# Masked attention pooling of keys, scored by a two-layer PReLU network

A Trainium2 kernel in raw Bass, and a series of changes to it. Each change is traced through the code, then its result is given.

The kernel walks 128 tiles of 16 batch rows in a software pipeline whose steps `run_steps` emits for every engine, with eight key slots and a lag of five tiles between scoring and pooling. For each tile the tensor engine transposes the keys and multiplies them by per-row weights that gpsimd builds from `qT`; the scalar engine adds `bias`, the vector engine applies the PReLU, and a second matmul gathers the scores of four tiles (a group) in `scoreP`. The vector and scalar engines turn a group's scores into masked softmax weights. These pass through `probs_dram` to reach the key layout `probs_k`, from which gpsimd forms `pool_w` for the pooling matmuls. Dependencies between engines and DMA queues, and most of those between instructions of one engine, are carried by counting semaphores, and many buffers have two halves.

## The reference

~~~python
import numpy as np
import jax
import jax.numpy as jnp
def _softmax(x, axis=-1):
    return jax.nn.softmax(x, axis=axis)
def _gelu(x):
    return jax.nn.gelu(x, approximate=True)
def _silu(x):
    return jax.nn.silu(x)
def _sigmoid(x):
    return jax.nn.sigmoid(x)
def _layernorm(x, axis=-1, eps=1e-05):
    m = jnp.mean(x, axis=axis, keepdims=True)
    v = jnp.var(x, axis=axis, keepdims=True)
    return (x - m) / jnp.sqrt(v + eps)
def _scatter_add(tgt, idx, src, axis=0):
    return tgt.at[idx].add(src)
def _segment_sum(src, seg, n):
    return jax.ops.segment_sum(src, seg, n)
kernel_name = 'mk_rec_standalone_d1_rec_r8_ef249e'
def setup_inputs(seed: int=0):
    np.random.seed(seed)
    _w = jnp.asarray
    def _rec_inputs():
        import jax
        import jax.numpy as jnp
        _rk = jax.random.key(seed)
        r_q = -9.80646e-05 + 1.00041 * jax.random.normal(jax.random.fold_in(_rk, 1), (2048, 128), jnp.float32)
        r_k = -9.97791e-05 + 0.999858 * jax.random.normal(jax.random.fold_in(_rk, 2), (2048, 200, 128), jnp.float32)
        r_mask = jax.random.randint(jax.random.fold_in(_rk, 3), (2048, 200), 0, 2, jnp.int32)
        return (r_q, r_k, r_mask)
    r_q, r_k, r_mask = _rec_inputs()
    def _L0_rec_setup():
        import jax, jax.numpy as jnp
        import numpy as np
        B, L, D, H = (512, 200, 128, 64)
        NEG = -1000000000.0
        key = jax.random.key(seed)
        ks = jax.random.split(key, 6)
        q = jax.random.normal(ks[0], (B, D), dtype=jnp.float32)
        k = jax.random.normal(ks[1], (B, L, D), dtype=jnp.float32)
        mask = jax.random.randint(ks[2], (B, L), 0, 2, dtype=jnp.int32)
        W1 = jax.random.normal(ks[3], (4 * D, H), dtype=jnp.float32) * (1.0 / np.sqrt(4 * D))
        b1 = jnp.zeros((H,), dtype=jnp.float32)
        alpha = jnp.full((1,), 0.25, dtype=jnp.float32)
        W2 = jax.random.normal(ks[4], (H, 1), dtype=jnp.float32) * (1.0 / np.sqrt(H))
        b2 = jnp.zeros((1,), dtype=jnp.float32)
        return {'q': q, 'k': k, 'mask': mask, 'W1': W1, 'b1': b1, 'alpha': alpha, 'W2': W2, 'b2': b2}
    _L0_rec_all = _L0_rec_setup()
    _L0_rec_in = {k: v for k, v in _L0_rec_all.items() if k in ('W1', 'b1', 'alpha', 'W2', 'b2')}
    del _L0_rec_all
    return {'r_q': r_q, 'r_k': r_k, 'r_mask': r_mask, 'L0_rec_W1': _L0_rec_in['W1'], 'L0_rec_b1': _L0_rec_in['b1'], 'L0_rec_alpha': _L0_rec_in['alpha'], 'L0_rec_W2': _L0_rec_in['W2'], 'L0_rec_b2': _L0_rec_in['b2']}
def reference(r_q, r_k, r_mask, L0_rec_W1, L0_rec_b1, L0_rec_alpha, L0_rec_W2, L0_rec_b2):
    import jax
    import jax.numpy as jnp
    def _L0_rec_ref(q, k, mask, W1, b1, alpha, W2, b2):
        import jax, jax.numpy as jnp
        import numpy as np
        B, L, D, H = (512, 200, 128, 64)
        NEG = -1000000000.0
        qe = jnp.broadcast_to(q[:, None, :], k.shape)
        feat = jnp.concatenate([qe, k, qe - k, qe * k], axis=-1)
        h = feat @ W1 + b1
        h = jnp.where(h >= 0, h, alpha[0] * h)
        a = (h @ W2 + b2)[..., 0]
        a = jnp.where(mask == 0, jnp.float32(NEG), a)
        w = jax.nn.softmax(a, axis=-1)
        return jnp.einsum('bl,bld->bd', w, k)
    y = _L0_rec_ref(r_q, r_k, r_mask, L0_rec_W1, L0_rec_b1, L0_rec_alpha, L0_rec_W2, L0_rec_b2)
    return y
_drawn_inputs = setup_inputs
def setup_inputs(seed=0):
    import zlib
    import numpy as np
    out = dict(_drawn_inputs(seed))
    spreads = {'L0_rec_b1': (0.0, 0.275)}
    factors = {}
    for name, (base, spread) in spreads.items():
        noise = np.random.default_rng([zlib.crc32(name.encode()), seed]).standard_normal(out[name].shape)
        drawn = base * np.exp(spread * noise) if base else spread * noise
        out[name] = jnp.asarray(drawn.astype(out[name].dtype))
    for name, factor in factors.items():
        out[name] = (out[name] * factor).astype(out[name].dtype)
    return out
~~~

## The kernel

This version passes the check below.

~~~python
from contextlib import ExitStack
import concourse.bass as bass
from concourse import mybir
F32 = mybir.dt.float32
I32 = mybir.dt.int32
ALU = mybir.AluOpType
ACT = mybir.ActivationFunctionType
AX_X = mybir.AxisListType.X
P = 128
B, L, D, H = 2048, 200, 128, 64
SUB = 16
KP = P // SUB
J = L // KP
TILES = B // SUB
GT = 4
GB = GT * SUB
GROUPS = TILES // GT
SLOTS = 8
LAG = 5
PAIRS = SUB // 2
PHASES = 4
BATCH = 4
BATCHES = [(j, min(j + BATCH, J)) for j in range(0, J, BATCH)]
NB = len(BATCHES)
QUADS = 4
QP = P // QUADS
HALF_Q = QP // 2
NEG = -1000000000.0
POOL_CUTS = [0, 7, 13, 19, 25]
def ge(eng, sem, value):
    if not isinstance(value, int) or value > 0:
        eng.wait_ge(sem, value)
def run_steps(eng, step):
    for s in range(SLOTS):
        step(0, s)
    with eng.Fori(1, TILES // SLOTS - 1) as it:
        for s in range(SLOTS):
            step(it, s)
    for n in range(TILES - SLOTS, TILES + LAG + 1):
        step(n // SLOTS, n % SLOTS)
def tile_at(it, s, back=0):
    at = s - back
    return it * SLOTS + at, at % SLOTS, it * (SLOTS // GT) + at // GT, at % GT
def round_of(it, s, back=0):
    return it + (s - back) // SLOTS
def inside(n, least, end):
    return not isinstance(n, int) or least <= n < end
def attention_pooling(nc, r_q, r_k, r_mask, W1, b1, alpha, W2, b2, out):
    k_tiles = r_k.rearrange("(n b) (i j) d -> n (b i) (j d)", b=SUB, i=KP)
    mask_rows = r_mask.rearrange("(g s c w) l -> g c s w l", s=GT, c=QUADS, w=SUB // QUADS)
    out_rows = out.rearrange("(g s p) d -> g p s d", s=GT, p=SUB)
    probs_dram = nc.dram_tensor("probs_scratch", [2, P, L], F32, kind="Internal").ap()
    probs_tiles = probs_dram.rearrange("x (c h s w) (i j) -> x h s c (w i) j", c=QUADS, h=2, s=GT, i=KP)[:, 0]
    with ExitStack() as ctx:
        def sb(name, shape, dt=F32):
            return ctx.enter_context(nc.sbuf_tensor(name, shape, dt))
        def ps(name, shape):
            return ctx.enter_context(nc.psum_tensor(name, shape, F32))
        def sem(name):
            return ctx.enter_context(nc.semaphore(name))
        keys = sb("keys", [P, SLOTS, J * D])
        keysT = sb("keysT", [P, 2, J * P])
        weff = sb("weff", [P, 2, SUB, H])
        weff_q = sb("weff_q", [P, SUB, H])
        hidden = sb("hidden", [P, 2, PAIRS // 2, L])
        act = sb("act", [P, 2, PAIRS // 2, L])
        masks = sb("masks", [P, 2, L], I32)
        masked = sb("masked", [P, 2, L], I32)
        logits = sb("logits", [P, L])
        expd = sb("expd", [P, L])
        probs = sb("probs", [P, 2, L])
        probs_k = sb("probs_k", [P, 2, GT, J])
        pool_w = sb("pool_w", [P, 2, J, SUB])
        parts = sb("parts", [P, 2, D])
        pooled = sb("pooled", [SUB, 2, GT * D])
        neg_max = sb("neg_max", [P, 1])
        exp_sum = sb("exp_sum", [P, 1])
        inv_sum = sb("inv_sum", [P, 1])
        ident = sb("ident", [P, P])
        own_b = sb("own_b", [P, SUB])
        quad_b = sb("quad_b", [P, SUB])
        neg = sb("neg", [P, L])
        q_sb = sb("q_sb", [P, B // P, D])
        qT = sb("qT", [P, B])
        w1 = sb("w1", [P, 4, H])
        wq_f = sb("wq_f", [P, H])
        wk_f = sb("wk_f", [P, H])
        wp_f = sb("wp_f", [P, H])
        wsum = sb("wsum", [P, 2, H])
        al = sb("al", [P, 1])
        sgn2 = sb("sgn2", [P, 1])
        sgn = sb("sgn", [P, 1])
        b1c = sb("b1c", [P, 1])
        b1s = sb("b1s", [P, 1])
        b2c = sb("b2c", [P, 1])
        w2c = sb("w2c", [P, 1])
        w2win = sb("w2win", [P, 2 * HALF_Q - 2])
        bias = sb("bias", [P, B // 2])
        trP = [ps(f"trP{x}", [P, BATCH * P]) for x in range(2)]
        hP = [ps(f"hP{x}", [P, 512]) for x in range(2)]
        scoreP = ps("scoreP", [P, 512])
        partP = ps("partP", [P, 512])
        pooledP = ps("pooledP", [P, 512])
        keys_in = [sem(f"keys_in{x}") for x in range(SLOTS)]
        mask_in = [sem(f"mask_in{x}") for x in range(2)]
        params_in = sem("params_in")
        consts_done = sem("consts_done")
        consts_base = sem("consts_base")
        zeroed = sem("zeroed")
        fold = sem("fold")
        qT_trans = sem("qT_trans")
        qT_done = sem("qT_done")
        bias_mm = sem("bias_mm")
        setup_done = sem("setup_done")
        trans_done = sem("trans_done")
        keysT_done = sem("keysT_done")
        weffq_done = sem("weffq_done")
        weff_done = sem("weff_done")
        main_done = sem("main_done")
        hidden_done = sem("hidden_done")
        act_done = sem("act_done")
        score_done = sem("score_done")
        logits_read = sem("logits_read")
        mask_ready = sem("mask_ready")
        logits_masked = sem("logits_masked")
        max_done = sem("max_done")
        exp_done = sem("exp_done")
        inv_done = sem("inv_done")
        probs_done = sem("probs_done")
        probs_out = sem("probs_out")
        probs_in = [sem(f"probs_in{x}") for x in range(2 * GT)]
        poolw_done = sem("poolw_done")
        part_done = sem("part_done")
        parts_done = sem("parts_done")
        pooled_done = sem("pooled_done")
        pooled_moved = sem("pooled_moved")
        out_done = [sem(f"out_done{x}") for x in range(2)]
        PARAMS = 9 * 16
        CONSTS = 4 + QUADS + 2
        block = ctx.enter_context(nc.Block())
        @block.sync
        def _(sp):
            def load_keys(n, s):
                sp.dma_start(keys[:, s, :], k_tiles[n]).then_inc(keys_in[s], 16)
            def load_mask(g, x):
                for c in range(QUADS):
                    sp.dma_start(masks[QP * c:QP * c + HALF_Q, x, :],
                                 mask_rows[g, c]).then_inc(mask_in[x], 16)
            sp.dma_start(w1[:], W1.rearrange("(c p) h -> p c h", p=P)).then_inc(params_in, 16)
            sp.dma_start(al[:], alpha.rearrange("(a b) -> a b", b=1).broadcast_to([P, 1])).then_inc(params_in, 16)
            sp.dma_start(b2c[:], b2.rearrange("(a b) -> a b", b=1).broadcast_to([P, 1])).then_inc(params_in, 16)
            for r in range(2):
                sp.dma_start(b1c[H * r:H * r + H, :], b1.rearrange("(a b) -> a b", b=1)).then_inc(params_in, 16)
                sp.dma_start(w2c[H * r:H * r + H, :], W2).then_inc(params_in, 16)
            q_v = r_q.rearrange("(t p) d -> p t d", p=P)
            load_keys(0, 0)
            for h in range(2):
                sp.dma_start(q_sb[:, 8 * h:8 * h + 8, :], q_v[:, 8 * h:8 * h + 8, :]).then_inc(params_in, 16)
            for n in range(1, SLOTS):
                load_keys(n, n)
                if n == 2:
                    sp.wait_ge(zeroed, 1)
                    load_mask(0, 0)
                    load_mask(1, 1)
            def step(it, s):
                n = tile_at(it, s)[0]
                if s % GT == 2 and inside(n, GT, TILES - GT):
                    g, x = tile_at(it, s)[2] + 1, (s // GT + 1) % 2
                    ge(sp, mask_ready, g - 1)
                    sp.wait_ge(zeroed, 1)
                    load_mask(g, x)
                if inside(n, LAG, TILES - SLOTS + LAG):
                    ge(sp, part_done, n - LAG + 1)
                    load_keys(n - LAG + SLOTS, (s - LAG) % SLOTS)
                if (s - LAG - 1) % GT == GT - 1 and inside(n, LAG + GT, TILES + LAG + 1):
                    g, x = tile_at(it, s, LAG + 1)[2], (s - LAG - 1) % SLOTS // GT
                    ge(sp, pooled_moved, g + 1)
                    sp.dma_start(out_rows[g], pooled[:, x, :].rearrange("p (s d) -> p s d", s=GT)
                                 ).then_inc(out_done[x], 16)
            run_steps(sp, step)
            for x in range(2):
                sp.wait_ge(out_done[x], 16 * (GROUPS // 2))
        @block.gpsimd
        def _(pool):
            g_ = nc.gpsimd
            g_.memset(ident[:], 0.0).then_inc(consts_base, 1)
            g_.memset(own_b[:], 1.0).then_inc(consts_base, 1)
            g_.memset(quad_b[:], 0.0).then_inc(consts_base, 1)
            g_.memset(neg[:], NEG).then_inc(consts_done, 1)
            pool.wait_ge(consts_base, 3)
            g_.affine_select(out=ident[:], in_=ident[:], compare_op=ALU.not_equal, fill=1.0, base=0,
                             pattern=[[-1, P]], channel_multiplier=1).then_inc(consts_done, 1)
            g_.affine_select(out=own_b[:], in_=own_b[:], compare_op=ALU.is_ge, fill=0.0, base=0,
                             pattern=[[-KP, SUB]], channel_multiplier=1).then_inc(consts_base, 1)
            pool.wait_ge(consts_base, 4)
            g_.affine_select(out=own_b[:], in_=own_b[:], compare_op=ALU.is_ge, fill=0.0, base=KP - 1,
                             pattern=[[KP, SUB]], channel_multiplier=-1).then_inc(consts_done, 1)
            for c in range(QUADS):
                if c:
                    pool.wait_ge(consts_base, 4 + c)
                g_.affine_select(out=quad_b[:], in_=quad_b[:], compare_op=ALU.not_equal, fill=1.0,
                                 base=-QP * c, pattern=[[-1, SUB]], channel_multiplier=1
                                 ).then_inc(consts_base if c < QUADS - 1 else consts_done, 1)
            pool.wait_ge(setup_done, 1)
            def weights(n, x):
                if isinstance(n, int):
                    q_n = qT[:, n * SUB:(n + 1) * SUB]
                else:
                    q_n = qT[:, bass.ds(n * SUB, SUB)]
                ge(pool, weff_done, n)
                g_.tensor_tensor(weff_q[:], q_n.unsqueeze(2).broadcast_to([P, SUB, H]),
                                 wp_f[:].unsqueeze(1).broadcast_to([P, SUB, H]), ALU.mult
                                 ).then_inc(weffq_done, 1)
                ge(pool, weffq_done, n + 1)
                ge(pool, main_done, (n - 1) * PHASES)
                g_.tensor_tensor(weff[:, x, :, :], weff_q[:], wk_f[:].unsqueeze(1).broadcast_to([P, SUB, H]),
                                 ALU.add).then_inc(weff_done, 1)
            weights(0, 0)
            def step(it, s):
                n = tile_at(it, s)[0]
                if inside(n, LAG, TILES + LAG):
                    m, ms, _, sg = tile_at(it, s, LAG)
                    x = ms // GT % 2
                    pool.wait_ge(probs_in[GT * x + sg], (round_of(it, s, LAG) + 1) * 16)
                    ge(pool, part_done, m - 1)
                    g_.tensor_tensor(pool_w[:, ms % 2, :, :],
                                     probs_k[:, x, sg, :].unsqueeze(2).broadcast_to([P, J, SUB]),
                                     own_b[:].unsqueeze(1).broadcast_to([P, J, SUB]), ALU.mult
                                     ).then_inc(poolw_done, 1)
                if inside(n, 0, TILES - 1):
                    weights(n + 1, (s + 1) % 2)
            run_steps(pool, step)
        @block.scalar
        def _(act_e):
            a_ = nc.scalar
            act_e.wait_ge(setup_done, 1)
            def hidden_pairs(n, s, q):
                ge(act_e, main_done, n * PHASES + q + 1)
                for k in range(2):
                    u = 2 * q + k
                    a, v = u // (PAIRS // 2), u % (PAIRS // 2)
                    if v == 0:
                        ge(act_e, act_done, 2 * n + a - 1)
                    if isinstance(n, int):
                        bias_u = bias[:, n * PAIRS + u:n * PAIRS + u + 1]
                    else:
                        bias_u = bias[:, bass.ds(n * PAIRS + u, 1)]
                    a_.activation(hidden[:, a, v, :], hP[q % 2][:, k * L:(k + 1) * L], ACT.Identity,
                                  bias=bias_u).then_inc(hidden_done, 1)
            def step(it, s):
                n = tile_at(it, s)[0]
                if inside(n, LAG + 1, TILES + LAG + 1):
                    m, ms, _, _ = tile_at(it, s, LAG + 1)
                    ge(act_e, part_done, m + 1)
                    ge(act_e, pooled_done, m - 1)
                    a_.activation(parts[:, ms % 2, :], partP[:, 0:D], ACT.Copy).then_inc(parts_done, 1)
                for q in range(PHASES):
                    scored = s % GT == 0 and inside(n, GT, TILES + 1)
                    g, x = tile_at(it, s, GT)[2], (s // GT + 1) % 2
                    if q == 2 and scored:
                        ge(act_e, poolw_done, (g - 1) * GT)
                        ge(act_e, probs_done, g + 1)
                        act_e.dma_start(probs_dram[x], probs[:, x, :]).then_inc(probs_out, 16)
                    if q == 3 and scored:
                        ge(act_e, probs_out, (g + 1) * 16)
                        for t in range(GT):
                            act_e.dma_start(probs_k[:, x, t, :], probs_tiles[x, t]
                                            ).then_inc(probs_in[GT * x + t], 16)
                    if q == 1 and scored:
                        ge(act_e, max_done, g + 1)
                        ge(act_e, probs_done, g)
                        a_.activation(expd[:], logits[:], ACT.Exp, bias=neg_max[:], accum_out=exp_sum[:]
                                      ).then_inc(exp_done, 1)
                    if inside(n, 0, TILES):
                        hidden_pairs(n, s, q)
                    if q == 1 and (s - LAG - 1) % GT == GT - 1 and inside(n, LAG + GT, TILES + LAG + 1):
                        _, ms, g, _ = tile_at(it, s, LAG + 1)
                        x = ms // GT % 2
                        ge(act_e, pooled_done, (g + 1) * GT)
                        ge(act_e, out_done[x], round_of(it, s, LAG + 1) * 16)
                        a_.activation(pooled[:, x, :], pooledP[0:SUB, :], ACT.Copy).then_inc(pooled_moved, 1)
            run_steps(act_e, step)
        @block.vector
        def _(dve):
            v_ = nc.vector
            v_.memset(scoreP[:], 0.0)
            v_.memset(partP[:], 0.0)
            v_.memset(w2win[:], 0.0).then_inc(fold, 1)
            v_.memset(masks[:].rearrange("p a l -> p (a l)"), 0).then_inc(zeroed, 1)
            dve.wait_ge(params_in, PARAMS)
            v_.tensor_scalar(sgn2[:], al[:], 1.0, 2.0, ALU.is_le, ALU.mult).then_inc(fold, 1)
            v_.tensor_tensor(wsum[:, 0, :], w1[:, 0, :], w1[:, 2, :], ALU.add).then_inc(fold, 1)
            v_.tensor_tensor(wsum[:, 1, :], w1[:, 1, :], w1[:, 2, :], ALU.subtract).then_inc(fold, 1)
            dve.wait_ge(fold, 4)
            v_.tensor_scalar(sgn[:], sgn2[:], 1.0, None, ALU.subtract).then_inc(fold, 1)
            dve.wait_ge(fold, 5)
            v_.tensor_scalar(wq_f[:], wsum[:, 0, :], sgn[:], None, ALU.mult)
            v_.tensor_scalar(wk_f[:], wsum[:, 1, :], sgn[:], None, ALU.mult)
            v_.tensor_scalar(wp_f[:], w1[:, 3, :], sgn[:], None, ALU.mult)
            v_.tensor_scalar(b1s[:], b1c[:], sgn[:], None, ALU.mult)
            for r in range(2):
                v_.tensor_scalar(w2win[H * r:H * r + H, HALF_Q - 2 + r:HALF_Q - 1 + r],
                                 w2c[H * r:H * r + H, :], sgn[H * r:H * r + H, :], None, ALU.mult
                                 ).then_inc(fold, 1)
            for t in range(B // P // BATCH):
                dve.wait_ge(qT_trans, t + 1)
                v_.tensor_copy(qT[:, t * BATCH * P:(t + 1) * BATCH * P], trP[t % 2][:]).then_inc(qT_done, 1)
            for c in range(2):
                dve.wait_ge(bias_mm, c + 1)
                v_.tensor_scalar(bias[:, c * 512:(c + 1) * 512], hP[c][:], b1s[:], None, ALU.add
                                 ).then_inc(fold, 1)
            dve.wait_ge(fold, 9)
            dve.wait_ge(consts_done, 4)
            v_.tensor_copy(sgn2[:], sgn[:]).then_inc(setup_done, 1)
            def move_batch(n, s, b):
                if b == 0:
                    ge(dve, main_done, (n - 1) * PHASES)
                ge(dve, trans_done, n * NB + b + 1)
                j0, j1 = BATCHES[b]
                v_.tensor_copy(keysT[:, s % 2, j0 * P:j1 * P], trP[(s * NB + b) % 2][:, 0:(j1 - j0) * P]
                               ).then_inc(keysT_done, 1)
            def activate(n, s, a):
                ge(dve, hidden_done, (2 * n + a + 1) * (PAIRS // 2))
                ge(dve, score_done, 2 * n + a - 1)
                h_ = hidden[:, a, :, :].rearrange("p v l -> p (v l)")
                v_.scalar_tensor_tensor(act[:, a, :, :].rearrange("p v l -> p (v l)"), h_, al[:], h_,
                                        ALU.mult, ALU.max).then_inc(act_done, 1)
            def mask_scores(g, x):
                ge(dve, score_done, (g + 1) * (2 * GT))
                ge(dve, exp_done, g)
                v_.tensor_scalar(logits[:].rearrange("p (i j) -> p j i", i=KP),
                                 scoreP[:, 0:L].rearrange("p (j i) -> p j i", i=KP), b2c[:], None, ALU.add
                                 ).then_inc(logits_read, 1)
                dve.wait_ge(consts_done, 1)
                ge(dve, logits_read, g + 1)
                ge(dve, mask_ready, g + 1)
                v_.copy_predicated(logits[:], masked[:, x, :], neg[:]).then_inc(logits_masked, 1)
                ge(dve, logits_masked, g + 1)
                v_.tensor_reduce(neg_max[:], logits[:], AX_X, ALU.max, negate=True).then_inc(max_done, 1)
            def normalise(g, x):
                ge(dve, exp_done, g + 1)
                v_.reciprocal(inv_sum[:], exp_sum[:]).then_inc(inv_done, 1)
                ge(dve, inv_done, g + 1)
                ge(dve, probs_out, (g - 1) * 16)
                v_.tensor_scalar(probs[:, x, :], expd[:], inv_sum[:], None, ALU.mult).then_inc(probs_done, 1)
            for b in range(NB):
                move_batch(0, 0, b)
            def step(it, s):
                n = tile_at(it, s)[0]
                scored = s % GT == 0 and inside(n, GT, TILES + 1)
                g, x = tile_at(it, s, GT)[2], (s // GT + 1) % 2
                for q in range(PHASES):
                    if inside(n, 0, TILES - 1):
                        for b in range(2 * q, min(2 * q + 2, NB)):
                            move_batch(n + 1, (s + 1) % SLOTS, b)
                    if q == 0 and scored:
                        mask_scores(g, x)
                    if q == 1 and scored:
                        normalise(g, x)
                    if q % 2 and inside(n, 0, TILES):
                        activate(n, s, q // 2)
                    if q == 2 and s % GT == 1 and inside(n, 0, TILES):
                        dve.wait_ge(mask_in[s // GT], (it + 1) * (16 * QUADS))
                        ge(dve, logits_masked, tile_at(it, s)[2] - 1)
                        v_.tensor_scalar(masked[:, s // GT, :], masks[:, s // GT, :], 0, None, ALU.is_equal
                                         ).then_inc(mask_ready, 1)
            run_steps(dve, step)
        @block.tensor
        def _(pe):
            t_ = nc.tensor
            pe.wait_ge(params_in, PARAMS)
            pe.wait_ge(consts_done, 4)
            for t in range(B // P):
                if t % BATCH == 0 and t >= 2 * BATCH:
                    pe.wait_ge(qT_done, t // BATCH - 1)
                mm = t_.transpose(trP[t // BATCH % 2][:, t % BATCH * P:(t % BATCH + 1) * P], q_sb[:, t, :],
                                  ident[:])
                if t % BATCH == BATCH - 1:
                    mm.then_inc(qT_trans, 1)
            pe.wait_ge(fold, 7)
            pe.wait_ge(qT_done, B // P // BATCH)
            for c in range(2):
                for r in range(2):
                    mm = t_.matmul(hP[c][H * r:H * r + H, :], wq_f[:],
                                   qT[:, 1024 * c:1024 * (c + 1)].rearrange("p (n c a r) -> p r n a c", c=QUADS, a=2, r=2)[:, r],
                                   start=True, stop=True)
                mm.then_inc(bias_mm, 1)
            def transpose_batch(n, s, rnd, b):
                if b == 0:
                    pe.wait_ge(keys_in[s], (rnd + 1) * 16)
                ge(pe, keysT_done, n * NB + b - 1)
                j0, j1 = BATCHES[b]
                for j in range(j0, j1):
                    mm = t_.transpose(trP[(s * NB + b) % 2][:, (j - j0) * P:(j - j0 + 1) * P],
                                      keys[:, s, j * D:(j + 1) * D], ident[:])
                mm.then_inc(trans_done, 1)
            def first_layer(n, s, q):
                if q == 0:
                    ge(pe, keysT_done, (n + 1) * NB)
                    ge(pe, weff_done, n + 1)
                ge(pe, hidden_done, 2 * (n * PHASES + q - 1))
                kT = keysT[:, s % 2, :].rearrange("p (j c) -> p j c", j=J)
                for k in range(2):
                    for r in range(2):
                        b = 4 * (2 * (q % 2) + k) + 2 * (q // 2) + r
                        mm = t_.matmul(hP[q % 2][H * r:H * r + H, k * L:(k + 1) * L], weff[:, s % 2, b, :],
                                       kT[:, :, b * KP:(b + 1) * KP], start=True, stop=True)
                mm.then_inc(main_done, 1)
            def second_layer(n, s, g, a):
                ge(pe, act_done, 2 * n + a + 1)
                if s % GT == 0 and a == 0:
                    ge(pe, logits_read, g)
                t = 2 * (s % GT) + a
                for c in range(QUADS):
                    mm = t_.matmul(scoreP[QP * c:QP * c + HALF_Q, 0:L],
                                   w2win[:, HALF_Q - 2 - 2 * t:2 * HALF_Q - 2 - 2 * t],
                                   act[:, a, c, :], start=(t == 0), stop=(t == 2 * GT - 1))
                mm.then_inc(score_done, 1)
            def pool_keys(m, ms, q):
                if q == 0:
                    ge(pe, poolw_done, m + 1)
                    ge(pe, parts_done, m)
                for j in range(POOL_CUTS[q], POOL_CUTS[q + 1]):
                    c = j % QUADS
                    mm = t_.matmul(partP[QP * c:QP * c + SUB, 0:D], pool_w[:, ms % 2, j, :],
                                   keys[:, ms, j * D:(j + 1) * D], start=(j < QUADS), stop=(j + QUADS >= J))
                if q == PHASES - 1:
                    mm.then_inc(part_done, 1)
            def add_parts(m, ms, g):
                ge(pe, parts_done, m + 1)
                if ms % GT == 0:
                    ge(pe, pooled_moved, g)
                t_.matmul(pooledP[0:SUB, (ms % GT) * D:(ms % GT + 1) * D], quad_b[:], parts[:, ms % 2, :],
                          start=True, stop=True).then_inc(pooled_done, 1)
            pe.wait_ge(setup_done, 1)
            for b in range(NB):
                transpose_batch(0, 0, 0, b)
            def step(it, s):
                n = tile_at(it, s)[0]
                for q in range(PHASES):
                    if inside(n, 0, TILES - 1):
                        for b in range(2 * q, min(2 * q + 2, NB)):
                            transpose_batch(n + 1, (s + 1) % SLOTS, round_of(it, s, -1), b)
                    if inside(n, 0, TILES):
                        first_layer(n, s, q)
                    if q == 0 and inside(n, 1, TILES + 1):
                        second_layer(n - 1, (s - 1) % SLOTS, tile_at(it, s, 1)[2], 1)
                    if q == 2 and inside(n, 0, TILES):
                        second_layer(n, s, tile_at(it, s)[2], 0)
                    if q == 0 and inside(n, LAG + 1, TILES + LAG + 1):
                        add_parts(*tile_at(it, s, LAG + 1)[:3])
                    if inside(n, LAG, TILES + LAG):
                        pool_keys(n - LAG, (s - LAG) % SLOTS, q)
            run_steps(pe, step)
_INS = ["r_q", "r_k", "r_mask", "L0_rec_W1", "L0_rec_b1", "L0_rec_alpha", "L0_rec_W2", "L0_rec_b2"]
def kernel(**inputs):
    import numpy as np
    import concourse.bacc as bacc
    from concourse.bass_utils import run_bass_kernel_spmd
    nc = bacc.Bacc("TRN2", target_bir_lowering=False, num_devices=1)
    arrays, args = {}, []
    for name in _INS:
        a = np.ascontiguousarray(inputs[name])
        arrays[f"in_{name}"] = a
        args.append(nc.dram_tensor(f"in_{name}", a.shape, mybir.dt.from_np(a.dtype), kind="ExternalInput").ap())
    args.append(nc.dram_tensor("out_rows", (B, D), F32, kind="ExternalOutput").ap())
    attention_pooling(nc, *args)
    r = run_bass_kernel_spmd(nc, [arrays], core_ids=[0])
    return r.results[0]["out_rows"]
~~~

## The check

Each version is built for the chip and then run in the instruction-level simulator with its race detector on. The run must end, and the outputs must be finite and agree with the reference within bounds. A version can fail by a data race (a PSUM bank conflict among them), a semaphore race, a deadlock, NaN or inf, wrong values, a read of memory that it has not written, or a refusal by the build. The simulator fills memory that was never written with NaN and refuses most reads of bytes that still belong to an earlier tile.

## Change 1, to the kernel above

~~~diff
--- before.py
+++ after.py
@@ -128,7 +128,7 @@
         inv_done = sem("inv_done")
         probs_done = sem("probs_done")
         probs_out = sem("probs_out")
-        probs_in = [sem(f"probs_in{x}") for x in range(2 * GT)]
+        probs_in = [sem(f"probs_in{x}") for x in range(GT)]
         poolw_done = sem("poolw_done")
         part_done = sem("part_done")
         parts_done = sem("parts_done")
@@ -221,7 +221,7 @@
                 if inside(n, LAG, TILES + LAG):
                     m, ms, _, sg = tile_at(it, s, LAG)
                     x = ms // GT % 2
-                    pool.wait_ge(probs_in[GT * x + sg], (round_of(it, s, LAG) + 1) * 16)
+                    pool.wait_ge(probs_in[sg], (tile_at(it, s, LAG)[2] + 1) * 16)
                     ge(pool, part_done, m - 1)
                     g_.tensor_tensor(pool_w[:, ms % 2, :, :],
                                      probs_k[:, x, sg, :].unsqueeze(2).broadcast_to([P, J, SUB]),
@@ -265,7 +265,7 @@
                         ge(act_e, probs_out, (g + 1) * 16)
                         for t in range(GT):
                             act_e.dma_start(probs_k[:, x, t, :], probs_tiles[x, t]
-                                            ).then_inc(probs_in[GT * x + t], 16)
+                                            ).then_inc(probs_in[t], 16)
                     if q == 1 and scored:
                         ge(act_e, max_done, g + 1)
                         ge(act_e, probs_done, g)
~~~

The change halves the `probs_in` semaphores, so both halves of `probs_k` share one per `t`, and gpsimd waits for a count taken from the group number. Two things are to be checked: whether that count equals the increments made through group `g`, and whether at every step, the tail included, one group's load on `probs_in[t]` is known complete before the next group's is issued.

Each group issues one load per `t`, adding 16 to `probs_in[t]`, so groups 0 through g add `16 * (g + 1)`. gpsimd waits for `(tile_at(it, s, LAG)[2] + 1) * 16`, the same number.

Group g's loads go out in scalar step 4g + 4, phase 3. gpsimd's wait for group g - 1 with `sg == 3` belongs to tile 4g - 1, in the same step. Up to step 124 PE orders them: `pool_keys` waits for `poolw_done` 4g in phase 0, `first_layer(n, s, 1)` follows, and `hidden_pairs` waits for its `main_done`.

Step 128 has no `hidden_pairs`. Scalar's waits there include `part_done` 123, which covers tile 122 and so t = 0 to 2. `max_done` 32 rests on `score_done` 256, which PE issues before `pool_keys` of tile 123, and `poolw_done` is asked only for 120. None covers tile 123, so group 31 adds to `probs_in[3]` while gpsimd may still wait there for 496. The Trainium skill's page "DMA: Bandwidth & Descriptors" states that a second DMA's early completions can fill a shared count.

Verdict: it fails with a semaphore race.

Result: the version failed with a semaphore race.

~~~text
SemaphoreRace: Activation (I-1620) increments semaphore 138:probs_in3 from 496 to 512 and is not ordered after Pool (I-584)'s wait for it >= 496, which can be met by Activation (I-1549) (incremented it to 496) and also by this update: on hardware the wait may pass after either.
~~~

## Change 2, to the kernel above

~~~diff
--- before.py
+++ after.py
@@ -47,10 +47,11 @@
     return not isinstance(n, int) or least <= n < end
 def attention_pooling(nc, r_q, r_k, r_mask, W1, b1, alpha, W2, b2, out):
     k_tiles = r_k.rearrange("(n b) (i j) d -> n (b i) (j d)", b=SUB, i=KP)
-    mask_rows = r_mask.rearrange("(g s c w) l -> g c s w l", s=GT, c=QUADS, w=SUB // QUADS)
+    mask_rows = r_mask.rearrange("(g v c) l -> g c v l", v=HALF_Q, c=QUADS)
     out_rows = out.rearrange("(g s p) d -> g p s d", s=GT, p=SUB)
-    probs_dram = nc.dram_tensor("probs_scratch", [2, P, L], F32, kind="Internal").ap()
-    probs_tiles = probs_dram.rearrange("x (c h s w) (i j) -> x h s c (w i) j", c=QUADS, h=2, s=GT, i=KP)[:, 0]
+    probs_dram = nc.dram_tensor("probs_scratch", [B, L], F32, kind="Internal").ap()
+    probs_rows = probs_dram.rearrange("(g v c) l -> g c v l", v=HALF_Q, c=QUADS)
+    probs_tiles = probs_dram.rearrange("(g s b) (i j) -> g (b i) s j", s=GT, b=SUB, i=KP)
     with ExitStack() as ctx:
         def sb(name, shape, dt=F32):
             return ctx.enter_context(nc.sbuf_tensor(name, shape, dt))
@@ -128,7 +129,7 @@
         inv_done = sem("inv_done")
         probs_done = sem("probs_done")
         probs_out = sem("probs_out")
-        probs_in = [sem(f"probs_in{x}") for x in range(2 * GT)]
+        probs_in = [sem(f"probs_in{x}") for x in range(2)]
         poolw_done = sem("poolw_done")
         part_done = sem("part_done")
         parts_done = sem("parts_done")
@@ -164,6 +165,16 @@
                     load_mask(1, 1)
             def step(it, s):
                 n = tile_at(it, s)[0]
+                if s % GT == 0 and inside(n, GT, TILES + 1):
+                    g, x = tile_at(it, s, GT)[2], (s // GT + 1) % 2
+                    ge(sp, poolw_done, (g - 1) * GT)
+                    ge(sp, probs_done, g + 1)
+                    for c in range(QUADS):
+                        sp.dma_start(probs_rows[g, c],
+                                     probs[QP * c:QP * c + HALF_Q, x, :]
+                                     ).then_inc(probs_out, 16)
+                    ge(sp, probs_out, (g + 1) * (16 * QUADS))
+                    sp.dma_start(probs_k[:, x, :, :], probs_tiles[g]).then_inc(probs_in[x], 16)
                 if s % GT == 2 and inside(n, GT, TILES - GT):
                     g, x = tile_at(it, s)[2] + 1, (s // GT + 1) % 2
                     ge(sp, mask_ready, g - 1)
@@ -221,7 +232,8 @@
                 if inside(n, LAG, TILES + LAG):
                     m, ms, _, sg = tile_at(it, s, LAG)
                     x = ms // GT % 2
-                    pool.wait_ge(probs_in[GT * x + sg], (round_of(it, s, LAG) + 1) * 16)
+                    if sg == 0:
+                        pool.wait_ge(probs_in[x], (round_of(it, s, LAG) + 1) * 16)
                     ge(pool, part_done, m - 1)
                     g_.tensor_tensor(pool_w[:, ms % 2, :, :],
                                      probs_k[:, x, sg, :].unsqueeze(2).broadcast_to([P, J, SUB]),
@@ -255,24 +267,14 @@
                     ge(act_e, pooled_done, m - 1)
                     a_.activation(parts[:, ms % 2, :], partP[:, 0:D], ACT.Copy).then_inc(parts_done, 1)
                 for q in range(PHASES):
-                    scored = s % GT == 0 and inside(n, GT, TILES + 1)
-                    g, x = tile_at(it, s, GT)[2], (s // GT + 1) % 2
-                    if q == 2 and scored:
-                        ge(act_e, poolw_done, (g - 1) * GT)
-                        ge(act_e, probs_done, g + 1)
-                        act_e.dma_start(probs_dram[x], probs[:, x, :]).then_inc(probs_out, 16)
-                    if q == 3 and scored:
-                        ge(act_e, probs_out, (g + 1) * 16)
-                        for t in range(GT):
-                            act_e.dma_start(probs_k[:, x, t, :], probs_tiles[x, t]
-                                            ).then_inc(probs_in[GT * x + t], 16)
-                    if q == 1 and scored:
+                    if inside(n, 0, TILES):
+                        hidden_pairs(n, s, q)
+                    if q == 1 and s % GT == 0 and inside(n, GT, TILES + 1):
+                        g = tile_at(it, s, GT)[2]
                         ge(act_e, max_done, g + 1)
                         ge(act_e, probs_done, g)
                         a_.activation(expd[:], logits[:], ACT.Exp, bias=neg_max[:], accum_out=exp_sum[:]
                                       ).then_inc(exp_done, 1)
-                    if inside(n, 0, TILES):
-                        hidden_pairs(n, s, q)
                     if q == 1 and (s - LAG - 1) % GT == GT - 1 and inside(n, LAG + GT, TILES + LAG + 1):
                         _, ms, g, _ = tile_at(it, s, LAG + 1)
                         x = ms // GT % 2
@@ -355,8 +357,6 @@
                             move_batch(n + 1, (s + 1) % SLOTS, b)
                     if q == 0 and scored:
                         mask_scores(g, x)
-                    if q == 1 and scored:
-                        normalise(g, x)
                     if q % 2 and inside(n, 0, TILES):
                         activate(n, s, q // 2)
                     if q == 2 and s % GT == 1 and inside(n, 0, TILES):
@@ -364,6 +364,8 @@
                         ge(dve, logits_masked, tile_at(it, s)[2] - 1)
                         v_.tensor_scalar(masked[:, s // GT, :], masks[:, s // GT, :], 0, None, ALU.is_equal
                                          ).then_inc(mask_ready, 1)
+                    if q == 1 and scored:
+                        normalise(g, x)
             run_steps(dve, step)
         @block.tensor
         def _(pe):
@@ -382,7 +384,7 @@
             for c in range(2):
                 for r in range(2):
                     mm = t_.matmul(hP[c][H * r:H * r + H, :], wq_f[:],
-                                   qT[:, 1024 * c:1024 * (c + 1)].rearrange("p (n c a r) -> p r n a c", c=QUADS, a=2, r=2)[:, r],
+                                   qT[:, 1024 * c:1024 * (c + 1)].rearrange("p (a r c) -> p r a c", r=2, c=QUADS)[:, r],
                                    start=True, stop=True)
                 mm.then_inc(bias_mm, 1)
             def transpose_batch(n, s, rnd, b):
@@ -402,7 +404,7 @@
                 kT = keysT[:, s % 2, :].rearrange("p (j c) -> p j c", j=J)
                 for k in range(2):
                     for r in range(2):
-                        b = 4 * (2 * (q % 2) + k) + 2 * (q // 2) + r
+                        b = 8 * (q // 2) + 4 * r + 2 * (q % 2) + k
                         mm = t_.matmul(hP[q % 2][H * r:H * r + H, k * L:(k + 1) * L], weff[:, s % 2, b, :],
                                        kT[:, :, b * KP:(b + 1) * KP], start=True, stop=True)
                 mm.then_inc(main_done, 1)
~~~

The change renumbers batch rows, moves the `probs` store and `probs_k` load to the sync queue, and places `Exp` after `hidden_pairs` and `normalise` after `activate`. Two things are to be checked: whether `bias`, `first_layer`, `mask_rows`, `probs_rows` and `probs_tiles` agree on one row order, and whether each write of `probs[:, x, :]` is ordered after the four stores of group `g - 2`.

With `a = q // 2` and `c = 2 * (q % 2) + k`, `first_layer` uses row `8a + 4r + c`, and `"p (a r c) -> p r a c"` puts that row of tile n in `bias` column `8n + 4a + c`, the one `hidden_pairs` reads. `second_layer` writes it to quadrant c at `v = 4 * (s % GT) + 2a + r`. `mask_rows` and `probs_rows` send `(g v c)` there, batch row `64g + 4v + c = 64g + 16 * (s % GT) + 8a + 4r + c`. `probs_tiles` reads plain row order into partitions `(b i)`, as `k_tiles` does. All five agree.

`normalise(g)` waits for `probs_out` at `(g - 1) * 16`, less than the 64 per group, so the order must come from elsewhere. Sync issues the `probs_k` load of group g - 2 only after `probs_out` reaches `64 * (g - 1)`, with all four stores landed. gpsimd's product of tile 4g - 8 waits for that load on `probs_in[x]`. In step 4g + 1 PE waits for `poolw_done` 4g - 3 before `first_layer` phase 1, and in step 4g + 2 `move_batch` waits for the last `main_done` of tile 4g + 1. Group 31's wait falls in step 126, where `move_batch` still runs. `normalise(g)` comes later on the vector queue.

Verdict: it passes the check.

Result: the version passed the check.

## Change 3, on top of change 2

~~~diff
--- before.py
+++ after.py
@@ -343,7 +343,7 @@
                 ge(dve, exp_done, g + 1)
                 v_.reciprocal(inv_sum[:], exp_sum[:]).then_inc(inv_done, 1)
                 ge(dve, inv_done, g + 1)
-                ge(dve, probs_out, (g - 1) * 16)
+                ge(dve, probs_out, (g - 1) * (16 * QUADS))
                 v_.tensor_scalar(probs[:, x, :], expd[:], inv_sum[:], None, ALU.mult).then_inc(probs_done, 1)
             for b in range(NB):
                 move_batch(0, 0, b)
@@ -357,6 +357,8 @@
                             move_batch(n + 1, (s + 1) % SLOTS, b)
                     if q == 0 and scored:
                         mask_scores(g, x)
+                    if q == 1 and scored:
+                        normalise(g, x)
                     if q % 2 and inside(n, 0, TILES):
                         activate(n, s, q // 2)
                     if q == 2 and s % GT == 1 and inside(n, 0, TILES):
~~~

The change scales the `probs_out` wait in `normalise` by `QUADS` and adds a call to `normalise` before `activate`, keeping the later call. Two things are to be checked: whether the scaled wait matches the increments of the four stores per group, and whether `probs_done` and the writes of `probs[:, x, :]` stay in step with the sync engine's wait for `g + 1` and its stores.

Sync issues four stores per group, each adding 16 to `probs_out`. Groups 0 through g - 2 add `64 * (g - 1)`, and `(g - 1) * (16 * QUADS)` asks for exactly that. For group 0 the value is negative and `ge` emits nothing.

Both calls run on one scored step, so `probs_done` gains 2 per group against sync's wait for `g + 1`. Group 0's stores are released by the first product and are unordered against the second write of `probs[:, 0, :]`; group 1's wait for 2 is met by group 0 alone. These are faults, but an earlier instruction is met first.

In step 4 the vector queue holds reciprocal, product, `activate`, then the second call's reciprocal, which writes `inv_sum`. The first product reads `inv_sum` and signals only `probs_done`. The second reciprocal waits for `exp_done` 1, already passed, and `activate` waits for `hidden_done` 36, which scalar reaches before `Exp`, and `score_done` 7. No wait in between follows the product's completion, so the write of `inv_sum` is unordered after the read. `exp_sum` has not changed, so that overwrite alone would leave a chip's value intact; the detector still rejects it.

Verdict: it fails with a data race.

Result: the version failed with a data race.

~~~text
RaceCondition: Single-core race (core 0)
WRITE(inv_sum) without proper synchronization with prior op READ(inv_sum) which is DVE instruction #74, but this WRITE is only synchronized with DVE instructions through #73.
Prior Instruction I-1801 : DVE TensorScalarPtr wait:S[inv_done]>=1 out=[dt.float32@probs_set:[[400, 128], [1, 200]]] in=[dt.float32@expd_set:[[200, 128], [1, 200]], dt.float32@inv_sum_set:[[1, 128], [1, 1]]] op0=AluOpType.mult reverse0=False op1=AluOpType.bypass reverse1=False apply_transpose=False is_tensor_scalar_addr=False is_scalar_tensor_tensor=False is_tensor_tensor_scan=False negate_second_output=False  update:S[probs_done]++1
Current Instruction I-1806 : DVE Reciprocal wait:S[exp_done]>=1 out=[dt.float32@inv_sum_set:[[1, 128], [1, 1]]] in=[dt.float32@exp_sum_set:[[1, 128], [1, 1]]]  update:S[inv_done]++1
~~~

## Change 4, to the kernel above

~~~diff
--- before.py
+++ after.py
@@ -221,7 +221,8 @@
                 if inside(n, LAG, TILES + LAG):
                     m, ms, _, sg = tile_at(it, s, LAG)
                     x = ms // GT % 2
-                    pool.wait_ge(probs_in[GT * x + sg], (round_of(it, s, LAG) + 1) * 16)
+                    if sg == 0:
+                        pool.wait_ge(probs_in[x], (round_of(it, s, LAG) + 1) * 16)
                     ge(pool, part_done, m - 1)
                     g_.tensor_tensor(pool_w[:, ms % 2, :, :],
                                      probs_k[:, x, sg, :].unsqueeze(2).broadcast_to([P, J, SUB]),
~~~

The change makes gpsimd wait once per group, at `sg == 0`, on `probs_in[x]`, while the scalar engine's loads keep their `probs_in[GT * x + t]` semaphores. Two things are to be checked: whether `probs_in[x]` is incremented by a load into half `x` of `probs_k`, and whether that single wait orders all four loads of the group before the `pool_w` products that read them.

The scalar engine issues four loads per group, and load `t` of half `x` adds 16 to `probs_in[GT * x + t]`. For `x = 0` the new wait on `probs_in[0]` matches load t = 0. For `x = 1` it names `probs_in[1]`, which belongs to half 0 and t = 1, so group 1 would pass on a load of group 0. That fault first bites at tile 4.

Tile 1 comes sooner. It has group 0 and `sg == 1`, so the guard skips the wait, and the product reads `probs_k[:, 0, 1, :]`. Its writer is the t = 1 load, whose only signal is `probs_in[1]`, and of the `probs_in` semaphores gpsimd has waited on `probs_in[0]` alone. `ge(pool, part_done, m - 1)` has value 0 and emits nothing; the waits inside `weights` are on `weff_done`, `weffq_done` and `main_done`, and no other engine waits on any `probs_in`.

The t = 0 load was issued first on the same queue, but the Trainium skill's page "DMA: Bandwidth & Descriptors" states that completion is not FIFO per issuing engine. The t = 0 count says nothing about t = 1, so the read of `probs_k` races with the load that fills it.

Verdict: it fails with a data race.

Result: the version failed with a data race.

~~~text
RaceCondition: Single-core race (core 0)
READ(probs_k) without proper synchronization with prior op WRITE(probs_k) that updates probs_in1 to 16, but this READ only waited on probs_in1 >= 0. The prior op is SDMA packets on HWDGE queue of Activation (qActDynamicHW) engines 0,1,2,3 (#2 on engine 0).
Prior Instruction I-648 : ACT DMACopy out=[dt.float32@probs_k_set+25:[[200, 128], [1, 1], [1, 25]]] in=[dt.float32@probs_scratch_set+800:[[6400, 4], [25, 32], [1, 25]]] queue=qActDynamicHW mode=Copy oob_is_err=True cce_op=AluOpType.bypass single_packet=False ant_dge_precooked=False  update:S[probs_in1]+=16
[cut]
~~~

## Change 5, on top of change 2

~~~diff
--- before.py
+++ after.py
@@ -129,7 +129,7 @@
         inv_done = sem("inv_done")
         probs_done = sem("probs_done")
         probs_out = sem("probs_out")
-        probs_in = [sem(f"probs_in{x}") for x in range(2)]
+        probs_in = [sem(f"probs_in{x}") for x in range(2 * GT)]
         poolw_done = sem("poolw_done")
         part_done = sem("part_done")
         parts_done = sem("parts_done")
@@ -343,7 +343,7 @@
                 ge(dve, exp_done, g + 1)
                 v_.reciprocal(inv_sum[:], exp_sum[:]).then_inc(inv_done, 1)
                 ge(dve, inv_done, g + 1)
-                ge(dve, probs_out, (g - 1) * 16)
+                ge(dve, probs_out, (g - 1) * (16 * QUADS))
                 v_.tensor_scalar(probs[:, x, :], expd[:], inv_sum[:], None, ALU.mult).then_inc(probs_done, 1)
             for b in range(NB):
                 move_batch(0, 0, b)
~~~

The change enlarges the `probs_in` list to `2 * GT` semaphores and scales the `probs_out` wait in `normalise` by `QUADS`. Two things are to be checked: whether the sync load and the gpsimd wait still pair on the same `probs_in[x]` and count, and whether `probs_out` can always reach `(g - 1) * (16 * QUADS)` without the sync queue itself waiting on that `normalise`.

Sync issues one `probs_k` load per group with `.then_inc(probs_in[x], 16)`, x alternating 0, 1 with the group, and that load fills all four `s` slices of half x. gpsimd waits at `sg == 0` on `probs_in[x]` with `x = ms // GT % 2`, for `16 * (m // 8 + 1)`: one load per two groups, so count and index pair. Entries 2 to 7 of the longer list are neither raised nor awaited. The products with `sg` 1 to 3 follow on the gpsimd queue after that wait.

Stores of groups 0 through g - 2 add 64 each, and sync waits for that count itself before it issues the stores of group g - 1, so `(g - 1) * (16 * QUADS)` is met exactly when they have all landed. Sync issues the last of them in step 4g - 4, after `probs_done` g - 1, which `normalise(g - 2)` gives, and `poolw_done` `4 * (g - 3)`, which belongs to older tiles.

Sync's next stop on this chain is `probs_done` g in step 4g, from `normalise(g - 1)`. It waits for `normalise(g)` only in step 4g + 4, with the awaited stores long issued. Group 31 asks for 1920, which groups 0 to 29 supply. The scaled wait points to earlier groups, so it closes no circle.

Verdict: it passes the check.

Result: the version passed the check.
